# A change to a kernel

A Trainium2 kernel in raw Bass. Each change is traced through the code before it is run; then its result is given, and at the end why.

## The inputs

From the reference program:

~~~python
kernel_name = 'mk_prb_d2_jaxref_r8_c8ced8'
~~~

The reference program's inputs, by name, type and shape:

~~~text
L0_attn_x: float32 [2, 512, 256]
L0_attn_Wq: float32 [256, 128]
L0_attn_Wk: float32 [256, 128]
L0_attn_Wkg1: float32 [256, 16]
L0_attn_Wkg2: float32 [16, 128]
L0_attn_bkg2: float32 [128]
L0_attn_Wv: float32 [256, 256]
L0_attn_Wg: float32 [256, 256]
L0_attn_bg: float32 [256]
L0_attn_Wo: float32 [256, 256]
L0_attn_ln1_w: float32 [256]
L0_attn_ln2_w: float32 [256]
L0_attn_W1: float32 [256, 704]
L0_attn_W3: float32 [256, 704]
L0_attn_W2: float32 [704, 256]
L0_ffn_w_gate_up: float32 [2048, 256]
L0_ffn_w_proj: float32 [256, 1024]
L1_attn_w_qkv: float32 [256, 768]
L1_attn_b_qkv: float32 [768]
L1_attn_w_out: float32 [256, 256]
L1_attn_b_out: float32 [256]
L1_ffn_Wq: float32 [256, 256]
L1_ffn_Wk: float32 [256, 256]
L1_ffn_Wv: float32 [256, 256]
L1_ffn_Wo: float32 [256, 256]
L1_ffn_w_ln1: float32 [256]
L1_ffn_w_ln2: float32 [256]
L1_ffn_Wr: float32 [8, 256]
L1_ffn_Wg: float32 [8, 512, 256]
L1_ffn_Wu: float32 [8, 512, 256]
L1_ffn_Wd: float32 [8, 256, 512]
~~~

## The kernel

This version passes the check below. Parts that the changes do not touch are left out, as marked.

~~~python
import math
import numpy as np
import concourse.bass as bass
from concourse import mybir
from concourse.alu_op_type import AluOpType as ALU
F32 = mybir.dt.float32
F32R = mybir.dt.float32r
BF16 = mybir.dt.bfloat16
I32 = mybir.dt.int32
U32 = mybir.dt.uint32
ACT = mybir.ActivationFunctionType
AX = mybir.AxisListType
P = 128
D = 256
KC = D // P
CH = 512
NC = 2
TPC = CH // P
NT = NC * TPC
H = 16
HD = D // H
KD = 8
FF_STEPS = 8
SW = [128, 128, 128, 128, 96, 96]
SWO = [sum(SW[:i]) for i in range(6)]
SWH = sum(SW)
NE = 8
EI = 512
EPS = 1e-5
EPS_F32 = float(np.finfo(np.float32).eps)
RSQRT_SEED = float(0x5F3759DF)
NEG = -1.0e30
STACK_K = (0, 1, 2, 0, 1, 0)
STACK_Q = (0, 0, 0, 1, 1, 2)
STG = 512
SEGMENTS = [("kg1", 2 * P), ("q", 2 * P), ("k", 2 * P), ("kg2", P), ("v", 2 * D), ("g", 2 * D), ("o", 2 * D),
            ("w1", 2 * SWH), ("w3", 2 * SWH), ("w2", 6 * D), ("qkv1", 2 * 768), ("qkv0", 2 * 768),
            ("wo1", 2 * D), ("wr", 2 * P), ("wo0", 2 * D)]
def jobs():
    out, at = [], 0
    for name, n in SEGMENTS:
        for c in range(0, n, STG):
            m = min(STG, n - c)
            out.append((name, c, m, at + c))
        at += n
    return out
JOBS = jobs()
LAST_JOB = {name: i for i, (name, *_r) in enumerate(JOBS)}
BLOCKS = 2 * NC * CH // P + NE - 1
ROW = D + 2
EW = 3072
NYS = 4
EARLY = 3
XGA = 11
XG_PARTS = [(0, NC * CH // P), (NC * CH // P, NC * CH // P + XGA), (NC * CH // P + XGA, BLOCKS)]
ROUTE = [("tri", P), ("ones", P), ("carry", NE * NT), ("blocks", BLOCKS), ("ln2", D)]
CENTRE = KC * D
CONST = [("ident", P), ("sel", 4 * P), ("selt", 15 * H), ("rope", TPC * 8), ("iota", 8), ("one", 2), ("mask", P), ("grp", 2 * P)]
class Tally:
    def __init__(self, sem, order):
        self.sem, self.order, self.n = sem, order, 0
    def tick(self, key):
        self.n += 1
        known = self.order.setdefault(key, self.n)
        assert known == self.n, (key, known, self.n)
        return self.sem, 1
    def upto(self, key):
        return self.sem, self.order.get(key, 1)
def build(nc, orders, w_pack, t_pack, c_pack, r_pack, e_pack, vec_pack, bias_pack, blank_pack, x_in, out):
    from contextlib import ExitStack
    ctx = ExitStack()
    with ctx:
        tallies = {}
        def tally(name):
            tallies[name] = Tally(ctx.enter_context(nc.semaphore(name)), orders.setdefault(name, {}))
            return tallies[name]
        def sem(name):
            return ctx.enter_context(nc.semaphore(name))
        cursor = [(nc.sbuf_base + 31) // 32 * 32]
        limit = nc.sbuf_usable_end
        def at(name, shape, dt, offset):
            return nc.alloc_sbuf_tensor_at(name, [P, *shape], dt, offset=offset)
        def size(shape, dt):
            n = math.prod(shape) * (2 if dt == BF16 else 4)
            return (n + 31) // 32 * 32
        def sb(name, shape, dt):
            o = cursor[0]
            cursor[0] = o + size(shape, dt)
            assert cursor[0] <= limit, (name, cursor[0], limit)
            return at(name, shape, dt, o)
# ... lines 91 to 99 left out
        X = sb("X", [NT, D], F32)
        rows = sb("rows", [NT, ROW], F32)
        XN = rows[:, :, 0:D]
        xa_at = cursor[0]
        XA = sb("XA", [NT, D], F32)
# ... lines 105 to 110 left out
        NSTG = 3
# ... lines 112 to 123 left out
        QSX = at("QSX", [6, CH], F32, ah_at)
        region = cursor[0]
        def plan(items, start):
            o, made = start, {}
            for name, shape, dt in items:
                made[name] = at(name, shape, dt, o)
                o += size(shape, dt)
                assert o <= limit, (name, o, limit)
            return made, o
# ... lines 133 to 177 left out
        def flat(t):
            a = t[:]
            return a if len(a.shape) == 2 else a.rearrange("p a b -> p (a b)")
# ... lines 181 to 198 left out
        def weight_part(p_, i, half):
            return flat(moe[f"w{p_}{half}_{i % 2}"])
        def rows_bank(i):
            return (3, 1)[i] if i < 2 else 6
        def turned(n):
            if n == 3:
                return moe["A3h"], moe["A3l"], slice(0, CH), 0
            c = branch(n)[1]
            return XTh, XTl, slice(c * CH, (c + 1) * CH), c * TPC
        def block_rows_of(i):
            if i < NT:
                return rows[:, i, :]
            if i < XGA + NT:
                return moe["xga"][:, i - NT, :]
            return moe["xgc"][:, i - XGA - NT, :]
        L1 = {**l1, **p3x, **l1a, **l1b, **l1c, **l1d, **pta}
        CONSTS = 16 * (len(CONST) + 2)
# ... lines 216 to 224 left out
        def wv(t, n):
            return flat(t).rearrange("p (k n) -> p k n", n=n)
        banks = [ctx.enter_context(nc.psum_tensor(f"bank{i}", [P, CH], F32)) for i in range(8)]
        pieces = nc.dram_tensor("pieces", [4, 4, 3, P, CH], BF16).ap()
        results = nc.dram_tensor("results", [(2 * NT + BLOCKS) * P, D], F32).ap()
        sorted_rows = nc.dram_tensor("sorted_rows", [BLOCKS * P, ROW], F32).ap()
# ... lines 231 to 285 left out
        p_h = tally("part_high")
        p_r = tally("part_rest")
        p_m = tally("part_mid")
        p_l = tally("part_low")
        v_ready = tally("v_rows")
        ones_set = tally("v_ones")
        mx = tally("row_max")
        mxp = tally("row_max_parts")
        mT_ready = tally("row_max_rows")
        ex = tally("probabilities")
        pv = tally("attention_sums")
        o_sb = tally("attention_copied")
        xbias = tally("out_bias_added")
        x_sum = tally("residual_summed")
        gate_e = tally("router_exp")
        setup = tally("constants_cast")
        blank_set = tally("blank_row_set")
        mixed = tally("choices_marked")
        placed = tally("slots_ready")
        share_set = tally("row_shares_set")
        wsh = tally("block_weights_high")
        wsl = tally("block_weights_low")
        bxh = tally("block_rows_high")
        bxl = tally("block_rows_low")
        bgate = tally("block_gate")
        bhid = tally("block_hidden")
        bht = tally("block_hidden_turned")
        by = tally("block_result")
        summed = tally("output_summed")
        units = [("ff", c) for c in range(NC)] + [("sw", c) for c in range(NC)]
        steps, first = [], {}
        for u in units:
            first[u] = len(steps)
            n = FF_STEPS if u[0] == "ff" else 6
            steps += [(u, m, n) for m in range(n)]
        def steps_of(u):
            return [s for s in range(len(steps)) if steps[s][0] == u]
        FF = [s for c in range(NC) for s in steps_of(("ff", c))]
        SWS = [s for c in range(NC) for s in steps_of(("sw", c))]
        LAG = 2
        PN = [0, 2, 1, 3]
        def branch(n):
            return 1 - n // 2, n % 2
        def tile(u):
            a, c = branch(PN[u // TPC])
            return a, c, c * TPC + u % TPC
        PIECES = [0, 4, 8, 10, 1, 5, 2, 6, 9, 11, 3, 7]
        N_GLA = NC * H
        def x_bank(c, v, k):
            if c == 0:
                return (2 if v == "x1" else 4) + k
            return 4 + k
        def p_bank(c, j):
            return ((0, 1, 2, 4, 5, 6, 7, 3), (4, 5, 5, 4, 5, 4, 5, 4))[c][j]
        VALUE = [0, 2, 4, 6, 1, 3, 5, 7]
        def readout(i):
            return L0["QS"][:, i % 8, :] if i % 8 < 2 else QSX[:, i % 8 - 2, :]
        ff_slot = {6 + int(1.5 * s): s for s in FF}
        later = {10: [("ot", 0, 0)], 18: [("ot", 0, 1)], 34: [("ot", 1, 1)]}
        TERN_BANKS = (3, 6, 7)
        pj = lambda c, *js: [("proj", c, j) for j in js]
        low_at = lambda c, *js: [("low", c, j) for j in js]
        tr = lambda c, v, *ks: [("tr", c, v, k) for k in ks]
        PROLOGUE = [("norm", 0, 0), ("norm", 0, 1)] + tr(0, "x1", 0, 1) + [("cast",), ("norm", 1, "stat")] + pj(0, 0)
        PROLOGUE += [("norm", 1, "guess"), ("norm", 1, "newton")] + pj(0, 1, 7) + [("z", 0)] + pj(0, 2) + [("e1", 0)] + pj(0, 3)
        PROLOGUE += [("sp", 0)] + low_at(0, 3) + pj(0, 4) + [("norm", 1, 1)] + pj(0, 5, 6) + low_at(0, 5, 6)
        PROLOGUE += [("ternA", PIECES[0]), ("ternA", PIECES[1])]
        timed = []
        def put(slot, *items):
            timed.extend((slot, it) for it in items)
        for i in range(N_GLA):
            put(i, ("rep", i), ("upd", i), ("scan", i), ("read", i))
        RED_SLOT = [6, 10, 14, 18, 22, 26, 30, 33]
        for g in range(N_GLA // 4):
            put(RED_SLOT[g], ("red", g))
        for n, p in enumerate(PIECES):
            put(max(n - 1, 0), ("tern", p, 0))
            put(n, ("tern", p, 1))
            put(n + 1, ("tern", p, 2))
            if n >= 2:
                put(n - 2, ("ternA", p))
        put(0, *low_at(0, 4), *tr(1, "x1", 0))
        put(1, *tr(1, "x1", 1))
        put(2, *pj(1, 0))
        put(3, *pj(1, 1))
        put(4, *pj(1, 7, 2))
        put(5, ("z", 1))
        put(6, ("e1", 1))
        put(7, ("sp", 1))
        put(5, *pj(1, 3))
        for t in range(TPC):
            put(2 * t + 1, ("xn", t))
        put(6, *pj(1, 4), *low_at(1, 3))
        put(7, *pj(1, 5), *low_at(1, 4))
        put(8, *pj(1, 6), *low_at(1, 5))
        put(9, *low_at(1, 6), *tr(0, "xt", 0))
        put(10, *tr(0, "xt", 1), *tr(1, "xt", 0))
        put(11, *tr(1, "xt", 1))
        SILU_SLOT = [8, 9, 10, 11]
        for c in range(NC):
            for pr in range(2):
                put(SILU_SLOT[2 * c + pr], ("silug", c, pr))
        FF_SLOT = [12, 13, 14, 15, 16, 17, 18, 19, 21, 22, 23, 24, 25, 26, 27, 28]
        OUT_SLOT = [14, 15, 16, 17, 18, 19, 20, 21, 23, 24, 25, 26, 27, 28, 29, 30]
        for s in FF:
            put(FF_SLOT[s], ("in", s), ("hm", s))
            put(OUT_SLOT[s], ("out", s))
        put(22, ("ss", 0))
        put(34, ("ss", 1))
        W_SLOT = [29, 30, 30, 31, 31, 32]
        for j in range(6):
            put(W_SLOT[j], ("w", ("w1", "w3")[j // 3], j % 3))
        W2_SLOT = [34, 34, 34]
        for j in range(3):
            put(W2_SLOT[j], ("w", "w2", j))
        put(11, ("ot", 0, 0))
        put(19, ("ot", 0, 1))
        put(19, ("otok", 0, 0))
        put(20, ("otok", 0, 1))
        GN_SLOT = [21, 24, 25]
        for n in range(3):
            put(GN_SLOT[n], ("gn", 0, n + 1))
        for pr in range(2):
            put(21 + pr, ("gate", 0, pr))
        put(27, ("ot", 1, 0))
        put(26, ("got", 0, 0))
        put(27, ("got", 0, 1))
        put(28, ("wo", 0, 0))
        put(29, ("wo", 0, 1))
        put(32, ("rms", 0, 0))
        put(33, ("xat", 0, 0), ("xat", 0, 1))
        put(33, ("ot", 1, 1))
        SW_AT = 35
        TAIL = [[("otok", 1, 0)], [("otok", 1, 1)], [("gate", 1, 0), ("gate", 1, 1)], [("gn", 1, 1)], [("gn", 1, 2)], [("gn", 1, 3)],
                [("got", 1, 0)], [("got", 1, 1)],
                [("wo", 1, 0)], [("wo", 1, 1)], [("rms", 1, 0)], [("xat", 1, 0)], [("xat", 1, 1)],
                [("ln", 0, 1)], [("l1", 0, "x1", 0), ("l1", 0, "x1", 1)]]
        TAIL_AT = [0, 0, 0, 0, 1, 1, 2, 2, 3, 3, 3, 4, 4, 9, 10]
        for x, at_ in zip(TAIL, TAIL_AT):
            put(SW_AT + at_, *x)
        SW_OUT = [2, 3, 4, 5, 6, 7, 8, 9, 10, 11, 12, 13]
        for i, s in enumerate(SWS):
            put(SW_AT + i, ("in", s), ("hm", s), ("qkvw", i))
            put(SW_AT + SW_OUT[i], ("out", s))
        SWO_AT = [8, 8, 12]
        put(SW_AT + SWO_AT[0], ("swout", 0))
        put(SW_AT + SWO_AT[1], ("ln", 0, 0))
        put(SW_AT + SWO_AT[2], ("l1", 0, "xt", 0), ("l1", 0, "xt", 1))
        LATE = {"PE": {}, "ACT": {"hm": 1}, "POOL": {"hm": 1, "read": 1},
                "DVE": {"upd": 1, "scan": 1, "tern": 1, "hm": 1, "tr": 1, "proj": 1, "otok": 1, "wo": 1, "ss": 1, "got": 1, "xat": 1}}
        RANK = {"PE": ("rep", "in", "tern", "red", "out"), "ACT": ("in", "hm", "ternA"),
                "POOL": ("read", "tern", "hm"), "DVE": ("tern0", "hm", "upd", "tern", "scan")}
        def order_of(engine):
            def place(entry):
                slot, it = entry
                late = LATE[engine].get(it[0], 0) if slot < SW_AT or it[0] == "hm" else 0
                op = it[0]
                if engine == "DVE" and op == "tern" and it[2] == 0:
                    op = "tern0"
                if engine == "DVE" and it in (("upd", 0), ("scan", 0)):
                    late = 0
                rank = RANK[engine].index(op) if op in RANK[engine] else len(RANK[engine])
                return slot + late, rank
            return PROLOGUE + [it for _, it in sorted(timed, key=place)] + ORDER
        ORDER = []
        NORM_1 = [("ln", 1, 0), ("ln", 1, 1), ("l1", 1, "x1", 0), ("l1", 1, "x1", 1), ("l1", 1, "xt", 0), ("l1", 1, "xt", 1)]
        beside = {}
        for x, at_ in zip(NORM_1, [1, 3, 5, 5, 6, 7]):
            beside.setdefault(at_, []).append(x)
        N_TILES = 2 * NT
        ORDER += [("xb", 0), ("ones", 0), ("swout", 1)]
        for u in range(N_TILES + 3):
            if u < N_TILES:
                ORDER.append(("qk", u))
            if 0 <= u - 2 < N_TILES:
                ORDER.append(("feat", u - 2))
            if 0 <= u - 3 < N_TILES:
                ORDER.append(("mid", u - 3))
            ORDER += beside.get(u, [])
        ORDER += [("xb", 1), ("w", "wo1"), ("w", "wr"), ("w", "wo0")]
        ST_LAG = 8
        N_HEADS = 4 * H
        QUADS = N_HEADS // 4
        CHAIN_AT = [0, 1, 2, 3, 4, 5, 6, 7, 8, 9, 10, 12, 12, 13]
        after = {}
        for n in range(4):
            a, c = branch(n)
            at0 = H * n + 21
            chain = [("at", n, 0), ("at", n, 1), ("wout", n, 0), ("wout", n, 1)]
            if a == 1:
                chain += [("xm", c, 0), ("xm", c, 1), ("xm", c, 2), ("xm", c, 3), ("mt", c, 0), ("mt", c, 1), ("lg", c),
                          ("lgt", c), ("rt", c, 0), ("rt", c, 1)]
            for x, at_ in zip(chain, CHAIN_AT):
                after.setdefault(at0 + at_, []).append(x)
        for x, at_ in (("rank",), H + 35), (("place",), H + 36), (("put", 0), H + 37), (("owner",), H + 37), (("put", 1), H + 39):
            after.setdefault(at_, []).append(x)
        stack_at = {}
        for n in range(1, 4):
            for half in range(2):
                for j in range(3):
                    g = (4 + 6 * half + 2 * j) if n == 1 else H * (n - 1) + 8 * half + 2 * j
                    stack_at[g] = ("stk", n, half, j, g)
        for g in range(N_HEADS + ST_LAG):
            h_ = g - ST_LAG
            quad_end = g % 4 == 0 and 0 < g <= N_HEADS
            if quad_end:
                ORDER.append(("mxp", g // 4 - 1))
            if g < N_HEADS:
                ORDER.append(("s", g))
            if h_ > 4 and h_ % 4 != 0:
                q = h_ // 4 - 1
                ORDER += [("pv", q, j) for j in {1: (0,), 2: (1,), 3: (2, 3)}[h_ % 4]]
            if h_ >= 0:
                ORDER.append(("st", h_))
            if quad_end:
                ORDER.append(("mxq", g // 4 - 1))
            if g in stack_at:
                ORDER.append(stack_at[g])
            if h_ % 4 == 1 and h_ > 8:
                ORDER.append(("ott", h_ // 4 - 2))
            ORDER += after.get(h_, [])
            if h_ in (N_HEADS - 3, N_HEADS - 2):
                ORDER.append(("bw", 0, h_ - N_HEADS + 3))
        last = [x for k in sorted(after) if k >= N_HEADS for x in after[k]]
        ORDER += [("ott", QUADS - 2)] + [("pv", QUADS - 1, j) for j in range(TPC)] + [("ott", QUADS - 1), ("bx", 0)] + last[0:2]
        ORDER += [("bw", 1, 0), ("gu", 0), ("bx", 1), ("bw", 1, 1)] + last[2:] + [("ht", 0)]
        for i in range(1, BLOCKS):
            if i + 1 < BLOCKS:
                ORDER += [("bx", i + 1), ("bw", i + 1, 0)]
            ORDER.append(("gu", i))
            if i + 1 < BLOCKS:
                ORDER.append(("bw", i + 1, 1))
            ORDER += [("dn", i - 1), ("ht", i)]
        ORDER.append(("dn", BLOCKS - 1))
        ORDER += [("sum", h) for h in range(NT // 2)]
        def spare(c, i, op="otok"):
            return i if c == 1 else 4 + i if op == "xat" else 3
        def side(last, i):
            return 6 + i if last else 7
        def part_rows(at_, part):
            if at_ == 2:
                return L1["P3c"][:] if part == 2 else L1["P3x"][:, part]
            return L1["P3"][:, at_ % 3 % 2, part]
        def part3(u, part):
            return part_rows(u // TPC, part)[:, :, u % TPC * P:(u % TPC + 1) * P]
        def l1_bank(c, k):
            return 2 * c + k
        def mlp_banks(s):
            if steps[s][0][0] == "ff":
                return 4, 5, 6
            return (4, 5, 6) if (s - SWS[0]) % 2 == 0 else (2, 3, 6)
        tri, ones_m = L1["route"][:, 0:P], L1["route"][:, P:2 * P]
        carry = L1["route"][:, 2 * P:2 * P + NE * NT]
        block_no = L1["route"][:, 2 * P + NE * NT:2 * P + NE * NT + BLOCKS]
        ln2_row = L1["route"][:, 2 * P + NE * NT + BLOCKS:2 * P + NE * NT + BLOCKS + D]
        def rows_part(i):
            return [i < e for _b, e in XG_PARTS].index(True)
        block = ctx.enter_context(nc.Block())
        def stack(sp, n, half, j):
            h0, h1 = 8 * half, 8 * half + 8
            Q, K = stacks[n % 2]
            for i in (2 * j, 2 * j + 1):
                for dst, blk, part in ((K, 2, STACK_K[i]), (Q, 0, STACK_Q[i])):
                    src = pieces[n, blk + half, part].rearrange("(r h) t -> r h t", h=8)
                    sp.dma_start(dst[i:6 * HD:6, h0:h1, :], src).then_inc(s_stack[n % 2][half], 16)
        @block.sync
        def _(sp):
            sp.dma_start(X[:, 0:TPC, :], x_in[0].rearrange("(t p) d -> p t d", p=P)).then_inc(s_x[0], 16)
            o = 0
            for (name, n), t in zip(CONST, (ident, L0["acc"], L0["selt"], rope, iota8, one, maskf, L0["sq"])):
                src = c_pack[:, o:o + n]
                dst = flat(t)[:, 0:n]
                sp.dma_start(dst, src).then_inc(s_const, 16)
                o += n
            sp.dma_start(vec[:], vec_pack).then_inc(s_const, 16)
            sp.dma_start(bias[:], bias_pack).then_inc(s_const, 16)
            sp.dma_start(X[:, TPC:NT, :], x_in[1].rearrange("(t p) d -> p t d", p=P)).then_inc(s_x[1], 16)
            def load(j):
                if j >= NSTG:
                    sp.wait_ge(*w_split.upto(j - NSTG))
                _n, _c, m, src = JOBS[j]
                sp.dma_start(stg[:, j % NSTG, 0:m], w_pack[:, src:src + m]).then_inc(s_stg[j % NSTG], 16)
            n0 = LAST_JOB["o"] + 1
            for j in range(n0):
                load(j)
            for i, p in enumerate(PIECES):
                if i >= 2:
                    sp.wait_ge(*t_abs.upto((PIECES[i - 2], 1)))
                sp.dma_start(L0["wf"][:, i % 2, :], t_pack[:, p * CH:(p + 1) * CH]).then_inc(s_wf[i % 2], 16)
            sp.wait_ge(*t_abs.upto((PIECES[10], 1)))
            sp.dma_start(L0["wf"][:, 0, :], c_pack[:, o:o + CENTRE]).then_inc(s_centre, 16)
            spread = lambda t: t.rearrange("(p b) d -> p (b d)", p=P)
            sp.dma_start(spread(sorted_rows), spread(blank_pack)).then_inc(s_blank, 16)
            for j in range(n0, LAST_JOB["qkv0"] + 1):
                load(j)
            sp.wait_ge(*y.upto(SWS[-1]))
            sp.dma_start(L1["route"][:], r_pack).then_inc(s_route, 16)
            def write_pieces(at_):
                sp.wait_ge(*p_l.upto(4 * at_ + 3))
                for pc in range(3):
                    sp.dma_start(pieces[PN[at_], :, pc].rearrange("b p t -> p b t"), part_rows(at_, pc))\
                        .then_inc(s_pw[PN[at_]], 16)
            def ones_rows(slot):
                sp.dma_start(stacks[slot][1][96:99, :, :], L1["ones_row"][0:3, :].unsqueeze(1).broadcast_to([3, H, CH]))\
                    .then_inc(s_ones[slot], 16)
            sp.wait_ge(*ones_set.upto("row"))
            ones_rows(0)
            write_pieces(0)
            sp.wait_ge(s_pw[0], 48)
            for j in range(3):
                stack(sp, 0, 0, j)
            write_pieces(1)
            for j in range(3):
                stack(sp, 0, 1, j)
            write_pieces(2)
            write_pieces(3)
            sp.wait_ge(*mm.upto(("v", N_TILES // 2 - 1)))
            ones_rows(1)
            for j in range(LAST_JOB["qkv0"] + 1, len(JOBS)):
                load(j)
            for it in ORDER:
                if it[0] == "stk":
                    _, n, half, j, g = it
                    sp.wait_ge(*mm.upto(("s", g, 2)))
                    sp.wait_ge(s_pw[n], 48)
                    if n >= 2 and j == 0:
                        sp.wait_ge(*mm.upto(("st", H * (n - 2) + 8 * half + 7, 2)))
                    stack(sp, n, half, j)
            def expert_weights(k):
                if k == 0:
                    sp.wait_ge(*placed.upto("owner"))
                    sp.wait_ge(*mm.upto(("st", 3 * H - 1, 2)))
                elif k == EARLY:
                    sp.wait_ge(*pv.upto(QUADS - 1))
                elif k == NE - EARLY:
                    sp.wait_ge(*mm.upto(("wout", 3, 1)))
                e0 = sp.value_load(L1["load_i"][0:1, k:k + 1], min_val=0, max_val=(NE - 1) * P)
                at_ = (k + EARLY) % NE * EW
                sp.dma_start(wall[:, at_:at_ + EW], e_pack[bass.ds(e0, P), :]).then_inc(s_wb[k], 16)
            def sorted_part(j):
                b0, b1 = XG_PARTS[j]
                src = sorted_rows[b0 * P:b1 * P, :].rearrange("(b p) d -> p b d", p=P)
                dst = (rows[:], moe["xga"][:], moe["xgc"][:])[j]
                sp.dma_start(dst, src).then_inc(s_xg[j], 16)
            for k in range(2):
                expert_weights(k)
            for j in range(2):
                sp.wait_ge(s_put[j], 16 * NT)
            sorted_part(0)
            for k in range(2, EARLY):
                expert_weights(k)
            for k in range(EARLY, NE):
                expert_weights(k)
            sp.wait_ge(*w_split.upto(len(JOBS) - 1))
            sp.wait_ge(*mm.upto(("wout", 3, 1)))
            sorted_part(1)
            sorted_part(2)
            for i in range(NYS):
                sp.wait_ge(s_res[i], 16 * ((BLOCKS - 1 - i) // NYS + 1))
            for h in range(NT // 2):
                for j in range(2):
                    r0 = (j * NT + 2 * h) * P
                    sp.dma_start(moe["yt"][:, j, 2 * h:2 * h + 2, :], results[r0:r0 + 2 * P, :].rearrange("(t p) d -> p t d", p=P))\
                        .then_inc(s_yt[h], 16)
            for h in range(NT // 2):
                sp.wait_ge(*summed.upto(h))
                c, t0 = h // 2, h % 2 * 2 * P
                sp.dma_start(out[c, t0:t0 + 2 * P, :].rearrange("(t p) d -> p t d", p=P), X[:, 2 * h:2 * h + 2, :])\
                    .then_inc(s_out, 16)
            sp.wait_ge(s_out, 16 * (NT // 2))
        @block.tensor
        def _(pe):
            held = {}
            place_of = []
            def read_place(i):
                place_of.append(pe.value_load(L1["place_i"][0:1, i:i + 1], min_val=0, max_val=(NE - 1) * EW))
            def claim(b, who, key):
                if b in held:
                    pe.wait_ge(*held[b][0].upto(held[b][1]))
                held[b] = (who, key)
            def transposes(b, rows, n=TPC):
                for t in range(n):
                    last = nc.tensor.transpose(banks[b][:, t * P:(t + 1) * P], rows(t), ident[:])
                return last
            def product(outap, terms, start=True, stop=True, **kw):
                n = len(terms)
                for i, (a, b_) in enumerate(terms):
                    last = nc.tensor.matmul(outap, a, b_, start=start and i == 0, stop=stop and i == n - 1, **kw)
                return last
            def feature(b, w, n, col, M, xh, xl, c):
                h_, l_ = wv(Wh[w], n), wv(Wl[w], n)
                cs = slice(c * CH, (c + 1) * CH)
                terms = []
                for k in range(KC):
                    terms += [(h_[:, k, col:col + M], xh[:, k, cs]), (h_[:, k, col:col + M], xl[:, k, cs]),
                              (l_[:, k, col:col + M], xh[:, k, cs])]
                return product(banks[b][0:M, :], terms)
            def token(outap, w, n, col, N, xh, xl, t, **kw):
                h_, l_ = wv(Wh[w], n), wv(Wl[w], n)
                ts = slice(t * P, (t + 1) * P)
                terms = []
                for k in range(KC):
                    terms += [(xh[:, k, ts], h_[:, k, col:col + N]), (xh[:, k, ts], l_[:, k, col:col + N]),
                              (xl[:, k, ts], h_[:, k, col:col + N])]
                return product(outap, terms, **kw)
            def wait_w(name):
                pe.wait_ge(*w_split.upto(LAST_JOB[name]))
            pe.wait_ge(s_const, CONSTS)
            def rows_to_features(c, v, k):
                src = XA if v == "x1" else XN
                pe.wait_ge(*(xn_pool if c else xn_ready).upto((0, c, v)))
                b, key = x_bank(c, v, k), (v, 0, c, k)
                claim(b, lo, key)
                transposes(b, lambda t: src[:, c * TPC + t, k * P:(k + 1) * P]).then_inc(*mm.tick(key))
# ... lines 700 to 756 left out
            def mlp_out(s, yb):
# ... lines 758 to 764 left out
                M = SW[m] if kind == "sw" else P
# ... lines 766 to 780 left out
            def square_sums(c):
                pe.wait_ge(*accr.upto(FF_STEPS * (c + 1) - 1))
                claim(3, dproj, ("ss", c))
                for t in range(TPC):
                    last = nc.tensor.matmul(banks[3][:, t:t + 1], L0["acc"][:, c, t * P:(t + 1) * P], one[:, 0:1],
                                            start=t == 0, stop=True, skip_group_check=True)
                last.then_inc(*mm.tick(("ss", c)))
            def to_tokens(c, pr):
                pe.wait_ge(*ot_copied.upto((c, 1)))
                b = spare(c, pr)
                claim(b, g_sq, (c, pr))
                pe.wait_ge(s_centre, 16)
                for i in range(2):
                    t = 2 * pr + i
                    last = product(banks[b][:, i * D:(i + 1) * D],
                                   [(L0["OT"][:, k, t * P:(t + 1) * P], L0["wf"][:, 0, k * D:(k + 1) * D]) for k in range(KC)])
                last.then_inc(*mm.tick(("otok", c, pr)))
            def replicate(i):
                c, d = i // H, i % H
                if d % 8 == 0:
                    pe.wait_ge(*lo.upto(("v", 0, c, d // 8, 1)))
                claim(d % 2, sc, i)
                cs = slice(c * CH, (c + 1) * CH)
                v = VALUE[d % 8]
                nc.tensor.matmul(banks[d % 2][:], L0["sel"][:, v % 4, :], L0["VT"][:, d // 8 * 2 + v // 4, cs], start=True, stop=True)\
                    .then_inc(*mm.tick(("rep", i)))
            def reduce(g):
                pe.wait_ge(*qs.upto(4 * g + 3))
                c, half = g // 4, g // 2 % 2
                if g % 2 == 0:
                    claim(2, ot_copied, (c, half))
                for j in range(4):
                    i = 4 * g + j
                    o = (7 - VALUE[i % 8]) * H + 32 * j
                    last = nc.tensor.matmul(banks[2][32 * j:32 * j + 32, :], L0["selt"][:, o:o + 32], readout(i),
                                            start=g % 2 == 0, stop=g % 2 == 1, skip_group_check=True)
                last.then_inc(*red.tick(g))
            def split_rows(v, c, k, src, b):
                pe.wait_ge(*tok.upto((v, c)))
                key = (v, 0, c, k)
                claim(b, lo, key)
                transposes(b, lambda t: src[:, t, k * P:(k + 1) * P]).then_inc(*mm.tick(key))
# ... lines 823 to 837 left out
            def to_feature(u):
                pe.wait_ge(*(rotated if tile(u)[0] == 0 else qk_act).upto(("qkt", u)))
                b = 4 + u % 2
                claim(b, p_r, u)
                transposes(b, lambda q: L1["qkt"][:, u % 3, q * P:(q + 1) * P]).then_inc(*mm.tick(("qkT", u)))
            S_GROUPS = [(2, (1,)), (1, (0, 2)), (0, (3,))]
            T_GROUPS = [(3, (0,)), (4, (1, 3)), (5, (2,))]
            def scores(g):
# ... lines 846 to 848 left out
                Q, K = stacks[n % 2]
# ... lines 850 to 859 left out
            def maxima_rows(q):
                pe.wait_ge(*mxp.upto(q))
                claim(7, mT_ready, q)
                bb = banks[7][:].bitcast(BF16)
                for t in range(TPC):
                    last = nc.tensor.transpose(bb[0:12, t * P:(t + 1) * P], L1["mtok"][:, t, :], identb[:])
                last.then_inc(*mm.tick(("mT", q)))
            def scores_t(g):
# ... lines 868 to 872 left out
                Q, K = stacks[n % 2]
# ... lines 874 to 883 left out
            PT_AT = [0, 512, 1024, 896]
# ... lines 885 to 904 left out
            def attend_rows(q):
                pe.wait_ge(*o_sb.upto(q))
                claim(7, tok, ("att", q))
                transposes(7, lambda t: L1["Osb"][:, t * P:(t + 1) * P]).then_inc(*mm.tick(("ott", q)))
            def block_transposes(i):
                pe.wait_ge(s_xg[rows_part(i)], 16)
                claim(rows_bank(i), bxl, i)
                for k in range(KC):
                    last = nc.tensor.transpose(banks[rows_bank(i)][:, k * P:(k + 1) * P], block_rows_of(i)[:, k * P:(k + 1) * P], ident[:])
                last.then_inc(*mm.tick(("bx", i)))
            def block_in(i):
                xh, xl = moe["xh"][:, i % 2], moe["xl"][:, i % 2]
                pe.wait_ge(*bxl.upto(i))
                for half, who in ((0, bgate), (1, bhid)):
                    b = 2 * half + i % 2
                    claim(b, who, i)
                    pe.wait_ge(*wsl.upto((i, half)))
                    wh, wl = (weight_part(p_, i, half).rearrange("p (k n) -> p k n", k=KC) for p_ in "hl")
                    terms = []
                    for k in range(KC):
                        terms += [(xh[:, k], wh[:, k]), (xl[:, k], wh[:, k]), (xh[:, k], wl[:, k])]
                    product(banks[b][:], terms).then_inc(*mm.tick(("gu", i, half)))
            def block_turn(i):
                pe.wait_ge(*bhid.upto(i))
                claim(4, bht, i)
                transposes(4, lambda t: moe["bhm"][:, i % 2, t * P:(t + 1) * P]).then_inc(*mm.tick(("ht", i)))
            def block_out(i):
                pe.wait_ge(*bht.upto(i))
                b = 5 + 2 * (i % 2)
                claim(b, by, i)
                pe.wait_ge(s_wb[min(i, NE - 1)], 16)
                w0 = place_of[i] + 2 * KC * EI
                product(banks[b][:, 0:D], [(moe["hT"][:, i % 2, m * P:(m + 1) * P], wall[:, bass.ds(w0 + m * D, D)])
                                           for m in range(EI // P)])\
                    .then_inc(*mm.tick(("dn", i)))
# ... lines 940 to 1048 left out
                    nc.tensor.matmul(banks[7][:, 0:NE * NT], ones_m, L1["before"][:], start=False, stop=True,
                                     skip_group_check=True)
# ... lines 1051 to 1064 left out
        def _(act):
            def link(ins):
                ins.then_inc(*act_chain.tick(act_chain.n))
                act.wait_ge(*act_chain.upto(act_chain.n - 1))
            def high(dst, b, key, scale=None, M=P):
                act.wait_ge(*mm.upto(key))
                src = banks[b][0:M, :]
                if scale is None:
                    ins = nc.scalar.copy(dst, src)
                else:
                    ins = nc.scalar.activation(dst, src, ACT.Copy, scale=scale)
                ins.then_inc(*hi.tick(key))
# ... lines 1077 to 1091 left out
            def value_high(c, h2):
                cs = slice(c * CH, (c + 1) * CH)
                act.wait_ge(*mm.upto(("v", 0, c, h2)))
                for s in range(2):
                    nc.scalar.copy(L0["VT"][0:64, 2 * h2 + s, cs], banks[p_bank(c, 3 + h2)][64 * s:64 * s + 64, :])\
                        .then_inc(*hi.tick(("v", 0, c, h2, s)))
            def absolute(p):
                i = PIECES.index(p)
                act.wait_ge(s_wf[i % 2], 16 * (i // 2 + 1))
                if i >= 4:
                    act.wait_ge(*mm.upto(("tern", PIECES[i - 4], 2)))
                    act.wait_ge(*t_sgn.upto(PIECES[i - 4]))
                nc.scalar.activation(L0["ab"][:, i % 4, :], L0["wf"][:, i % 2, :], ACT.Abs).then_inc(*t_abs.tick((p, 0)))
                nc.scalar.activation(L0["sgn"][:, i % 4, :], L0["wf"][:, i % 2, :], ACT.Sign).then_inc(*t_abs.tick((p, 1)))
            def mlp_gate(s, gb):
                (kind, c), m, n = steps[s]
                M = SW[m] if kind == "sw" else P
                act.wait_ge(*mm.upto(("gate", s)))
                if s >= 2:
                    act.wait_ge(*hmr.upto(s - 2))
                nc.scalar.activation(sg[0:M, s % 2, :], banks[gb][0:M, :], ACT.Silu).then_inc(*sgr.tick(s))
            def mlp_high(s):
                (kind, c), m, n = steps[s]
                M = SW[m] if kind == "sw" else P
                act.wait_ge(*hmr.upto(s))
                if kind == "sw":
                    if s >= FF[-1] + 4:
                        act.wait_ge(*y.upto(s - 3))
                    nc.scalar.copy(ah[0:M, s % 3, :], hm[0:M, s % 3, :]).then_inc(*ahr.tick(s))
                else:
                    if s >= 1:
                        act.wait_ge(*accr.upto(s - 1))
                    nc.scalar.activation(L0["sq"][:, 0, :], hm[:, s % 3, :], ACT.Square).then_inc(*sqr.tick(s))
            def part_high(u):
                at_ = u // TPC
                act.wait_ge(*mm.upto(("qkT", u)))
                if u % TPC == 0 and at_ == 2:
                    for k in range(KC):
                        act.wait_ge(*mm.upto(("x1", 1, 1, k)))
                if u % TPC == 0 and at_ == 3:
                    act.wait_ge(s_pw[PN[0]], 48)
                nc.scalar.copy(part3(u, 0), banks[4 + u % 2][:].rearrange("p (b n) -> p b n", b=4)).then_inc(*p_h.tick(u))
            def part_mid(u):
                act.wait_ge(*p_r.upto(u))
                nc.scalar.copy(part3(u, 1), L1["rr"][:, u % 2, :].rearrange("p (b n) -> p b n", b=4)).then_inc(*p_m.tick(u))
            def qk_scaled(u):
                act.wait_ge(*mm.upto(("qk", u)))
                if u >= 3:
                    act.wait_ge(*mm.upto(("qkT", u - 3)))
                nc.scalar.activation(L1["qkt"][:, u % 3, 0:D], banks[u % 2][:, 0:D], ACT.Copy, scale=HD ** -0.5)\
                    .then_inc(*qk_act.tick(("q", u)))
                nc.scalar.copy(L1["qkt"][:, u % 3, D:2 * D], banks[u % 2][:, D:2 * D]).then_inc(*qk_act.tick(("qkt", u)))
# ... lines 1144 to 1158 left out
            for it in order_of("ACT"):
# ... lines 1160 to 1243 left out
                elif op == "mxq":
# ... lines 1245 to 1250 left out
                    Q = stacks[q // 4 % 2][0]
# ... lines 1252 to 1310 left out
        def _(dve):
            def tell(ins):
                ins.then_inc(*dve_chain.tick(dve_chain.n))
            def told():
                dve.wait_ge(*dve_chain.upto(dve_chain.n - 1))
            def link(ins):
                tell(ins)
                told()
            def rsqrt_guess(y_, v, n, tmp):
                t_ = small[:, tmp, 0:n]
                link(nc.vector.tensor_single_scalar(t_.bitcast(I32), v.bitcast(I32), 1, ALU.logical_shift_right))
                link(nc.vector.tensor_scalar(y_.bitcast(I32), t_.bitcast(I32), -1.0, RSQRT_SEED, ALU.mult, ALU.add))
            def newton(y_, v, n, tmp, times, told_by=None):
                t_ = small[:, tmp, 0:n]
                for i in range(times):
                    link(nc.vector.scalar_tensor_tensor(t_, y_, -0.5, v, ALU.mult, ALU.mult))
                    link(nc.vector.tensor_tensor(t_, t_, y_, ALU.mult))
                    last = told_by if told_by and i == times - 1 else link
                    last(nc.vector.scalar_tensor_tensor(y_, t_, 1.5, y_, ALU.add, ALU.mult))
            def rsqrt(y_, v, n, tmp):
                rsqrt_guess(y_, v, n, tmp)
                newton(y_, v, n, tmp, 3)
            def stats(src, c):
                for t in range(TPC):
                    tell(nc.vector.bn_stats(st6[:, t, :], src[:, c * TPC + t, :]))
                told()
                for t in range(TPC):
                    tell(nc.vector.bn_aggr(mv[:, t, :], st6[:, t, :]))
                told()
# ... lines 1340 to 1353 left out
            def norm_rows(layer, c):
                r1, r2 = small[:, 1, 0:TPC], small[:, 1, TPC:2 * TPC]
                rows = [("xt", XN, r1), ("x1", XA, r2)]
                for v, dst, r in (rows if layer == 1 else rows[::-1]):
                    for t in range(TPC):
                        g = c * TPC + t
                        ins = nc.vector.tensor_scalar(dst[:, g, :], X[:, g, :], mv[:, t, 0:1], r[:, t:t + 1], ALU.subtract, ALU.mult)
                        if t < TPC - 1:
                            tell(ins)
                    ins.then_inc(*xn_ready.tick((layer, c, v)))
                for v in ("xt", "x1"):
                    dve.wait_ge(*xn_ready.upto((layer, c, v)))
            def low(dst, b, hi_t, key, scale=None):
                dve.wait_ge(*hi.upto(key))
                if scale is None:
                    ins = nc.vector.tensor_tensor(dst, banks[b][:], hi_t.bitcast(F32), ALU.subtract)
                else:
                    ins = nc.vector.scalar_tensor_tensor(dst, banks[b][:], scale, hi_t.bitcast(F32), ALU.mult, ALU.subtract)
                ins.then_inc(*lo.tick(key))
            def project(c, j):
                cs = slice(c * CH, (c + 1) * CH)
                if j == 0:
                    low(L0["KGl"][:], p_bank(c, 0), L0["KGh"][:], ("kg", 0, c))
                elif j in (3, 4):
                    value_low(c, j - 3)
                else:
                    gate_rows(c, j - 5)
            def value_low(c, h2):
                cs = slice(c * CH, (c + 1) * CH)
                for s in range(2):
                    dve.wait_ge(*hi.upto(("v", 0, c, h2, s)))
                    nc.vector.tensor_tensor(L0["VT"][64:128, 2 * h2 + s, cs], banks[p_bank(c, 3 + h2)][64 * s:64 * s + 64, :],
                                            L0["VT"][0:64, 2 * h2 + s, cs].bitcast(F32), ALU.subtract)\
                        .then_inc(*lo.tick(("v", 0, c, h2, s)))
            def gate_rows(c, pr):
                dve.wait_ge(*mm.upto(("g", c, pr)))
                t0 = c * TPC + 2 * pr
                nc.vector.tensor_tensor(XA[:, t0:t0 + 2, :], banks[p_bank(c, 5 + pr)][:].rearrange("p (t d) -> p t d", t=2),
                                        bias[:, 0:D].unsqueeze(1).broadcast_to([P, 2, D]), ALU.add)\
                    .then_inc(*dproj.tick(("g", c, pr)))
# ... lines 1394 to 1416 left out
            def mlp(s, ub):
                (kind, c), m, n = steps[s]
                M = SW[m] if kind == "sw" else P
# ... lines 1420 to 1429 left out
            def ff_out(c):
                u = ("ff", c)
                dve.wait_ge(*mm.upto(("ss", c)))
                v, r = small[:, 0, 0:TPC], small[:, 1, 0:TPC]
                nc.vector.tensor_scalar(v, banks[3][:, 0:TPC], 1.0 / 1024, EPS_F32, ALU.mult, ALU.add).then_inc(*dproj.tick(("ss", c)))
                dve.wait_ge(*dproj.upto(("ss", c)))
                rsqrt(r, v, TPC, 4)
                for t in range(TPC):
                    g = c * TPC + t
                    nc.vector.scalar_tensor_tensor(X[:, g, :], banks[6 + t // 2][:, t % 2 * D:(t % 2 + 1) * D], r[:, t:t + 1],
                                                   X[:, g, :], ALU.mult, ALU.add).then_inc(*ydone.tick((u, t)))
            def gla_update(i):
                c = i // H
                dve.wait_ge(*mm.upto(("rep", i)))
                if i % H == 0:
                    dve.wait_ge(*decay.upto(("a", c)))
                    dve.wait_ge(*proj.upto(("k", c)))
                nc.vector.tensor_tensor(banks[i % 2][:], L0["KT"][:, c * CH:(c + 1) * CH], banks[i % 2][:], ALU.mult)\
                    .then_inc(*ug.tick(i))
            def gla_scan(i):
                c = i // H
                dve.wait_ge(*ug.upto(i))
                if i >= 2:
                    dve.wait_ge(*qs.upto(i - 2))
                nc.vector.tensor_tensor_scan(L0["S"][:, i % 2, :], L0["AT"][:, c * CH:(c + 1) * CH], banks[i % 2][:], 0.0,
                                             ALU.mult, ALU.add).then_inc(*sc.tick(i))
# ... lines 1456 to 1470 left out
            def rms_factors(half):
                v, r = small[:, 0, 0:TPC], small[:, 1, 0:TPC]
                if half == 1:
                    link(nc.vector.tensor_tensor(v, mv[:, :, 0], mv[:, :, 0], ALU.mult))
                    link(nc.vector.scalar_tensor_tensor(v, v, EPS, mv[:, :, 1], ALU.add, ALU.add))
                    rsqrt_guess(r, v, TPC, 4)
                    newton(r, v, TPC, 4, 1)
                else:
                    newton(r, v, TPC, 4, 2)
            def rms_scale(c, dst, key):
                r = small[:, 1, 0:TPC]
                for t in range(TPC):
                    ins = nc.vector.tensor_scalar(dst[:, t, :], XA[:, c * TPC + t, :], r[:, t:t + 1], None, ALU.mult)
                    if t < TPC - 1:
                        tell(ins)
                ins.then_inc(*tok.tick((key, c)))
            def ln2_rows(c):
                r = small[:, 1, 0:TPC]
                dve.wait_ge(s_route, 16)
                for t in range(TPC):
                    g = c * TPC + t
                    ins = nc.vector.scalar_tensor_tensor(XN[:, g, :], XA[:, g, :], r[:, t:t + 1], ln2_row,
                                                         ALU.mult, ALU.mult)
                    if t < TPC - 1:
                        tell(ins)
                ins.then_inc(*tok.tick(("xm", c)))
            def rms_rows(c, dst, key):
                stats(XA, c)
                rms_factors(1)
                rms_factors(2)
                rms_scale(c, dst, key)
            def sw_out(c):
                u = ("sw", c)
                for pr in range(2):
                    dve.wait_ge(*y.upto(steps_of(u)[-1]))
                    t0 = c * TPC + 2 * pr
                    link(nc.vector.tensor_tensor(XA[:, t0:t0 + 2, :], banks[6 + pr][:].rearrange("p (t d) -> p t d", t=2),
                                                 XA[:, t0:t0 + 2, :], ALU.add))
                    for i in range(2):
                        nc.vector.tensor_tensor(X[:, t0 + i, :], X[:, t0 + i, :], XA[:, t0 + i, :], ALU.add)\
                            .then_inc(*ydone.tick((u, 2 * pr + i)))
                dve.wait_ge(*ydone.upto((u, TPC - 1)))
            def part_rest(u):
                dve.wait_ge(*p_h.upto(u))
                b4 = lambda t_: t_.rearrange("p (b n) -> p b n", b=4)
                if u >= 2:
                    dve.wait_ge(*p_l.upto(u - 2))
                nc.vector.tensor_tensor(b4(L1["rr"][:, u % 2, :]), b4(banks[4 + u % 2][:]), part3(u, 0), ALU.subtract)\
                    .then_inc(*p_r.tick(u))
# ... lines 1520 to 1535 left out
            def qk_rows(u):
                dve.wait_ge(*mm.upto(("qk", u)))
                if u >= 3:
                    dve.wait_ge(*mm.upto(("qkT", u - 3)))
                q = L1["qkt"][:, u % 3, :]
                nc.vector.tensor_tensor(q, banks[u % 2][:], bias[:, D:D + 512], ALU.add).then_inc(*dproj.tick(("qkt", u)))
            MX = small[:, 8, :]
            mxv = MX.rearrange("p (t h) -> p t h", h=H)
            def maxima(g):
                h = g % H
                for i_, (b, tiles) in enumerate([(2, (1,)), (1, (0, 2)), (0, (3,))]):
                    dve.wait_ge(*mm.upto(("s", g, i_)))
                    o = 0
                    for i in tiles:
                        w = (i + 1) * P
                        last = nc.vector.tensor_reduce(mxv[:, i, h:h + 1], banks[b][:, o:o + w], AX.X, ALU.max, negate=True)
                        o += w
                    last.then_inc(*mx.tick((g, i_)))
            def max_parts(q):
                dve.wait_ge(*mx.upto((4 * q + 3, 2)))
                if q >= 1:
                    dve.wait_ge(*mm.upto(("mT", q - 1)))
                mq = mxv[:, :, q % 4 * 4:q % 4 * 4 + 4]
                tv = lambda p_: L1["mtok"][:, :, p_ * 4:(p_ + 1) * 4]
                r = small[:, 9, 0:16].rearrange("p (t h) -> p t h", h=4)
                link(nc.vector.tensor_copy(tv(0), mq))
                link(nc.vector.tensor_tensor(r, mq, tv(0), ALU.subtract))
                link(nc.vector.tensor_copy(tv(1), r))
                nc.vector.tensor_tensor(tv(2), r, tv(1), ALU.subtract).then_inc(*mxp.tick(q))
                dve.wait_ge(*mxp.upto(q))
# ... lines 1566 to 1579 left out
            def out_rows(n, pr):
                a, c = branch(n)
                dve.wait_ge(*mm.upto(("wout", n, pr)))
                if a == 0:
                    dve.wait_ge(*x_sum.upto(c))
                t0 = c * TPC + 2 * pr
                src = banks[side(n == 3, pr)][:].rearrange("p (t d) -> p t d", t=2)
                dst, add = ((X, X), (XA, XN))[a]
                nc.vector.tensor_tensor(dst[:, t0:t0 + 2, :], src, add[:, t0:t0 + 2, :], ALU.add)\
                    .then_inc(*dproj.tick(("wout", n, pr)))
            def router_top(c):
                dve.wait_ge(*mm.upto(("lgt", c)))
                nc.vector.tensor_copy(L1["lgs"][:], banks[7][:].rearrange("p (t n) -> p t n", n=P)[:, :, 0:8])\
                    .then_inc(*dproj.tick(("lgt", c)))
                dve.wait_ge(*dproj.upto(("lgt", c)))
                for t in range(TPC):
                    tell(nc.vector.max(m8[:, t, :], L1["lgs"][:, t, :]))
                told()
            def router_index(c):
                for t in range(TPC):
                    tell(nc.vector.max_index(i8[:, t, :], m8[:, t, :], L1["lgs"][:, t, :]))
                told()
                nc.vector.tensor_tensor(small[:, 10, 0:TPC], m8[:, :, 1], m8[:, :, 0], ALU.subtract).then_inc(*dproj.tick(("gap", c)))
                link(nc.vector.tensor_copy(L1["choice"][:, c * TPC:(c + 1) * TPC, :], i8[:, :, 0:2]))
# ... lines 1604 to 1616 left out
            def count_before():
                both, upto_, before = L1["both"][:], L1["upto"][:], L1["before"][:]
                hot = L1["hot"][:].rearrange("p j e t -> p j (e t)")
                link(nc.vector.tensor_tensor(both, hot[:, 0], hot[:, 1], ALU.add))
                dve.wait_ge(s_route, 16)
                link(nc.vector.tensor_tensor_scan(upto_, carry, both, 0.0, ALU.mult, ALU.add))
                nc.vector.tensor_tensor(before, upto_, both, ALU.subtract).then_inc(*mixed.tick("before"))
                nc.vector.tensor_copy(rows[:, :, D], L1["share"][:, 0, :]).then_inc(*share_set.tick(0))
# ... lines 1625 to 1813 left out
        def _(pool):
            def low_job(j):
                name, c, m, _src = JOBS[j]
                pool.wait_ge(*w_high.upto(j))
                h_, l_ = flat(Wh[name])[:, c:c + m], flat(Wl[name])[:, c:c + m]
                nc.gpsimd.tensor_tensor(l_, stg[:, j % NSTG, 0:m], h_.bitcast(F32), ALU.subtract).then_inc(*w_split.tick(j))
            def split_job(j):
                name, c, m, _src = JOBS[j]
                pool.wait_ge(s_stg[j % NSTG], 16 * (j // NSTG + 1))
                h_, l_ = flat(Wh[name])[:, c:c + m], flat(Wl[name])[:, c:c + m]
                src = stg[:, j % NSTG, 0:m]
                nc.gpsimd.tensor_scalar(h_, src, 1.0, 0.0, ALU.mult, ALU.add).then_inc(*pool_chain.tick(pool_chain.n))
                pool.wait_ge(*pool_chain.upto(pool_chain.n - 1))
                nc.gpsimd.tensor_tensor(l_, src, h_.bitcast(F32), ALU.subtract).then_inc(*w_split.tick(j))
            def seg(name):
                for j in range(len(JOBS)):
                    if JOBS[j][0] == name:
                        split_job(j)
            for n in ("kg1", "q", "k", "kg2", "v", "g", "o"):
                seg(n)
            def norm_rows(c):
                r2 = small[:, 1, TPC:2 * TPC]
                pool.wait_ge(*factors.upto(c))
                for t in range(TPC):
                    g = c * TPC + t
                    ins = nc.gpsimd.tensor_scalar(XA[:, g, :], X[:, g, :], mv[:, t, 0:1], r2[:, t:t + 1], ALU.subtract, ALU.mult)
                ins.then_inc(*xn_pool.tick((0, c, "x1")))
            def norm_row(c, t):
                ins = nc.gpsimd.tensor_scalar(XN[:, c * TPC + t, :], X[:, c * TPC + t, :], mv[:, t, 0:1], small[:, 1, t:t + 1],
                                              ALU.subtract, ALU.mult)
                if t == TPC - 1:
                    ins.then_inc(*xn_pool.tick((0, c, "xt")))
            def difference(p):
                i = PIECES.index(p)
                pool.wait_ge(*t_scl.upto(p))
                if i >= 2:
                    pool.wait_ge(*mm.upto(("tern", PIECES[i - 2], 2)))
                nc.gpsimd.tensor_tensor(L0["over"][:, i % 2, :], L0["scl"][:, i % 2, :], L0["ab"][:, i % 4, :], ALU.subtract)\
                    .then_inc(*t_over.tick(p))
            def mlp(s):
                (kind, c), m, n = steps[s]
                M = SW[m] if kind == "sw" else P
# ... lines 1856 to 1867 left out
            def read_out(i):
                c = i // H
                pool.wait_ge(*sc.upto(i))
                if i >= 8:
                    pool.wait_ge(*red.upto(i // 4 - 2))
                if i % H == 0:
                    pool.wait_ge(*proj.upto(("q", c)))
                nc.gpsimd.tensor_tensor(readout(i), L0["QT"][:, c * CH:(c + 1) * CH], L0["S"][:, i % 2, :],
                                        ALU.mult).then_inc(*qs.tick(i))
            def rotate(u):
                pool.wait_ge(*dproj.upto(("qkt", u)))
                qv = L1["qkt"][:, u % 3, :].rearrange("p (b r h) -> p b r h", r=HD, h=8)
                wide = lambda lo_, n_: rope[:, u % TPC, lo_:lo_ + n_].unsqueeze(1).unsqueeze(3).broadcast_to([P, 4, n_, 8])
                rt = L1["rt"]
                for dst, src, w in ((rt[:, 0], qv[:, :, 0:4], wide(0, 4)), (rt[:, 1, :, 0:2], qv[:, :, 2:4], wide(4, 2)),
                                    (rt[:, 1, :, 2:4], qv[:, :, 0:2], wide(6, 2))):
                    nc.gpsimd.tensor_tensor(dst, src, w, ALU.mult).then_inc(*pool_chain.tick(pool_chain.n))
                pool.wait_ge(*pool_chain.upto(pool_chain.n - 1))
                nc.gpsimd.tensor_tensor(qv[:, :, 0:4], rt[:, 0], rt[:, 1], ALU.add).then_inc(*rotated.tick(("qkt", u)))
                pool.wait_ge(*rotated.upto(("qkt", u)))
# ... lines 1888 to 1968 left out
def pack_inputs(inp):
    f = {k: np.asarray(v) for k, v in inp.items()}
    def rows(w, n=None):
        K, N = w.shape
        kc = (K + P - 1) // P
        o = np.zeros((kc * P, n or N), w.dtype)
        o[:K, :N] = w
        return o.reshape(kc, P, -1).transpose(1, 0, 2).reshape(P, -1)
# ... lines 1977 to 2033 left out
def kernel(**inputs):
# ... lines 2035 to 2041 left out
    def program(orders):
        nc = _bacc.Bacc("TRN2", target_bir_lowering=False, num_devices=1)
        args = {k: nc.dram_tensor(k, list(v.shape), mybir.dt.from_np(v.dtype), kind="ExternalInput").ap()
                for k, v in arrays.items()}
        o = nc.dram_tensor("out", [NC, CH, D], F32, kind="ExternalOutput").ap()
        build(nc, orders, out=o, **args)
        return nc
# ... lines 2049 to 2054 left out
~~~

## The check

Each version is built for the chip and then run in the instruction-level simulator with its race detector on. The run must end, and the outputs must be finite and agree with the reference within bounds. A version can fail by a data race, a semaphore race, a deadlock, NaN or inf, wrong values, a read of memory that it has not written, or a refusal by the build. The simulator fills memory that was never written with NaN and refuses most reads of bytes that still belong to an earlier tile.

## Change 1, to the kernel above

~~~diff
--- before.py
+++ after.py
@@ -483,7 +483,7 @@
         for n in range(1, 4):
             for half in range(2):
                 for j in range(3):
-                    g = (4 + 6 * half + 2 * j) if n == 1 else H * (n - 1) + 8 * half + 2 * j
+                    g = (9 + 7 * half + 2 * j) if n == 1 else H * (n - 1) + 8 * half + 2 * j
                     stack_at[g] = ("stk", n, half, j, g)
         for g in range(N_HEADS + ST_LAG):
             h_ = g - ST_LAG
~~~

### Trace

1. The diff has one hunk, inside the loops that fill `stack_at`. For `n == 1` the key `g` changes from `4 + 6 * half + 2 * j` to `9 + 7 * half + 2 * j`. The value stored is `("stk", n, half, j, g)`. Touched through it: the Sync queue's calls of `stack`, the `stacks[1]` buffers, the DRAM tensor `pieces[1]`, the semaphores `s_stack[1][0]` and `s_stack[1][1]`, and the wait `mm.upto(("s", g, 2))`. No shape, PSUM bank or allocation changes.

2. Keys for `n == 1`. Before: half 0 gives 4, 6, 8 and half 1 gives 10, 12, 14. After: half 0 gives 9, 11, 13 and half 1 gives 16, 18, 20.

3. Keys for the other n, from `H * (n - 1) + 8 * half + 2 * j` with H = 16. For n = 2, half 0 gives 16, 18, 20 and half 1 gives 24, 26, 28. For n = 3, they are 32, 34, 36 and 40, 42, 44. Before the change all 18 keys differed.

4. Does half 1 of n = 1 keep its entries? `stack_at[g] = ...` is a plain dict assignment, and `for n in range(1, 4)` runs n = 1 first. The entries 16, 18, 20 are first `("stk", 1, 1, j, g)`, then are replaced by `("stk", 2, 0, j, g)`. The dict ends with 15 entries, and all three for (1, 1) are gone.

5. Does some other path load that half? `if g in stack_at: ORDER.append(stack_at[g])` emits one item per g. The Sync body calls `stack` directly only with n = 0, and otherwise through `it[0] == "stk"`. `ones_rows(1)` writes partitions 96 to 98 of K in `stacks[1]` and increments `s_ones[1]`, so it is no substitute. Rows 0 to 95, heads 8 to 15, of both tensors of `stacks[1]` are therefore not filled for n = 1.

6. Half 0 of n = 1. The DMAs wait for `("s", 9, 2)`, `("s", 11, 2)`, `("s", 13, 2)` and `s_pw[1]` at 48. Scores of n = 1 begin at g = 16, and the three predecessors do not depend on that slot. Moving the load later closes no cycle here; 13 is below 16. Each `stack` call issues 2 × 2 DMAs at 16, so three calls bring `s_stack[1][0]` to 3 × 64 = 192. This half is sound.

7. Half 1 of n = 1. `s_stack[1][1]` should likewise reach 192 before heads 8 to 15, that is g = 24 to 31. With no calls it stays at 0. The body of `scores` is left out around its waits, so the exact threshold is not visible; `s_stack[n % 2][half]` is the completion semaphore of these loads. The Trainium skill's DMA page says that a DMA's data is known to have landed only at its full completion count, which is what a correct consumer of this buffer has to wait for.

8. Could a later increment satisfy it? The only other writer of `s_stack[1][1]` is n = 3, half 1, keys 40, 42, 44. That call waits on `mm.upto(("s", 40, 2))`, and before it Sync must pass `("stk", 2, 1, 0, 24)`, which waits on `mm.upto(("s", 24, 2))`. The tensor queue reaches `scores(24)` first and would be held on `s_stack[1][1]`. PE waits for a DMA that Sync has not got, and Sync waits for PE's score 24. Nothing breaks this.

9. Does n = 2, half 0 break earlier? Its entries at 16, 18, 20 wait `("s", g, 2)`, `s_pw[2]` at 48 and, at j = 0, `("st", 7, 2)`. PE order has `st` 7 at loop index 15, before `s` 16. These waits and writes are unaltered, so no earlier overwrite of `stacks[0]` arises.

10. Could the builder or the tallies object? `Tally` keys are recorded by `tick` and the `mm` ticks are unaltered; a missing DMA trips no printed assert. Shapes and operands are unchanged, and the key collision raises no Python error.

11. Weighing: the lost load is certain on every schedule. If `scores` waits on the load semaphore, as its role demands, the result is a hang at score 24. Only if that hidden wait had another form would a read of unfilled bytes come first. The forecast is a deadlock, with the tensor queue stuck before `("s", 24, ·)` and Sync stuck at `("stk", 2, 1, 0, 24)`.

Verdict before the run: it deadlocks (chance of passing: 2 in 100).

### Result

The version deadlocked.

~~~text
DeadlockException: Deadlock detected!
simulate(): machine quiescent with 20 timeline(s) still parked — deadlock:
  core 0 I-10839: parked on SemWait { wait: SyncWait { sync_type: semaphore, id: 157, ant_name: Some("projection_taken"), wait_mode: sem_ge_imm, wait_value: Some(21), wait_reg: None }, receive_overhead_ns: 8 }
  core 0 I-2722: parked on SemWait { wait: SyncWait { sync_type: semaphore, id: 118, ant_name: Some("stack1_half1_loaded"), wait_mode: sem_ge_imm, wait_value: Some(192), wait_reg: None }, receive_overhead_ns: 12 }
  core 0 I-360: parked on SemWait { wait: SyncWait { sync_type: semaphore, id: 148, ant_name: Some("products_done"), wait_mode: sem_ge_imm, wait_value: Some(344), wait_reg: None }, receive_overhead_ns: 0 }
  core 0 I-6546: parked on SemWait { wait: SyncWait { sync_type: semaphore, id: 148, ant_name: Some("products_done"), wait_mode: sem_ge_imm, wait_value: Some(345), wait_reg: None }, receive_overhead_ns: 8 }
  core 0 I-8966: parked on SemWait { wait: SyncWait { sync_type: semaphore, id: 148, ant_name: Some("products_done"), wait_mode: sem_ge_imm, wait_value: Some(342), wait_reg: None }, receive_overhead_ns: 7 }
[cut]
~~~

## Why change 1 failed

Another version passed the same check. Against the failing version:

~~~diff
--- before.py
+++ after.py
@@ -483,7 +483,7 @@
         for n in range(1, 4):
             for half in range(2):
                 for j in range(3):
-                    g = (9 + 7 * half + 2 * j) if n == 1 else H * (n - 1) + 8 * half + 2 * j
+                    g = (9 + 6 * half + 2 * j) if n == 1 else H * (n - 1) + 8 * half + 2 * j
                     stack_at[g] = ("stk", n, half, j, g)
         for g in range(N_HEADS + ST_LAG):
             h_ = g - ST_LAG
~~~

With `g = (9 + 7 * half + 2 * j) if n == 1`, half 1 of n = 1 gets keys 16, 18 and 20. n = 2, half 0 has the same keys, and `stack_at[g] = ...` overwrites, so 15 of 18 entries remain. No `stk` item loads half 1 of `stacks[1]` for n = 1. Its twelve DMAs (three calls of four, 16 each) would have brought the semaphore to 192.

The message shows one instruction parked on `stack1_half1_loaded` at 192; this is likely the tensor queue at score 24, the first head of that half. The next increments would come from n = 3, keys 40, 42 and 44. Sync reaches those only after the item at key 24, which waits for `mm.upto(("s", g, 2))`. The parked `products_done` waits at 342 and 344 likely are the first and third score groups of head 24. Each side waits for the other.

The repair's `9 + 6 * half + 2 * j` gives 15, 17 and 19, odd keys that n = 2 and n = 3 never use. All 18 loads return, which is a cure. The deciding rule, distinct dict keys, comes from the code. A chip would hang too, because the built program lacks the increments (not run).

The trace in hindsight. The forecast was right. Step 4 decided it by finding the overwritten keys, and step 8 showed that n = 3 cannot supply the increments. Step 7 inferred the wait inside `scores`, whose lines are left out; the message confirms a wait on `stack1_half1_loaded` with the value 192. That also settles step 11's doubt about another form of wait. The exact instruction behind each parked id remains likely, as the message does not name its queue.

To carry over. When a formula that computes dict keys for scheduled loads changes, list every key from all branches and check that none coincide, then compare the remaining DMA increments with the count that the consumer waits for.
